# A change to a kernel

A Trainium2 kernel in Tile for eight cores. Each change is traced through the code before it is run; then its result is given, and at the end why.

## The inputs

From the reference program:

~~~python
kernel_name = 'mk_conv_preact_d2_conv_nchw64_r2_4a0ae2'
~~~

The reference program's inputs, by name, type and shape, before any split over the cores:

~~~text
x: bfloat16 [16, 32, 112, 112]
L1_conv_gn1_w: bfloat16 [32]
L1_conv_gn1_b: bfloat16 [32]
L1_conv_conv1_w: bfloat16 [32, 33, 3, 3]
L1_conv_conv1_b: bfloat16 [32]
L1_conv_gn2_w: bfloat16 [32]
L1_conv_gn2_b: bfloat16 [32]
L1_conv_conv2_w: bfloat16 [32, 33, 3, 3]
L1_conv_conv2_b: bfloat16 [32]
L1_conv_gn3_w: bfloat16 [32]
L1_conv_gn3_b: bfloat16 [32]
~~~

## The kernel

This version passes the check below.

~~~python
import numpy as np
import ml_dtypes
from concourse import mybir
import concourse.bass as bass
from concourse.replica_groups import get_dma_mask_from_physical
from concourse.libnrt import logical_to_physical_core_id, PhysicalAddress
F32 = mybir.dt.float32
BF = mybir.dt.bfloat16
ALU = mybir.AluOpType
AF = mybir.ActivationFunctionType
EPS = 1e-5
STEPS = 6
DT = 1.0 / STEPS
ORDER = ((1, 2, 3, 4, 5, 6, 0), (0, 1, 2, 3, 4, 5, 6))
N_ACT = 3
N_DVE = 7 - N_ACT
BIAS = 0.0
NPIX = 112 * 112
EB = 8
class Plan:
    def __init__(self):
        self.ops = []
        self.last_write = {}
        self.readers = {}
    def op(self, eng, dur, fn, r=(), w=(), after=0.0, bias=0.0):
        n = len(self.ops)
        deps = set()
        for k in r:
            if k in self.last_write:
                deps.add(self.last_write[k])
        for k in w:
            if k in self.last_write:
                deps.add(self.last_write[k])
            deps.update(self.readers.get(k, ()))
        deps.discard(n)
        for k in r:
            self.readers.setdefault(k, []).append(n)
        for k in w:
            self.last_write[k] = n
            self.readers[k] = []
        self.ops.append((eng, dur, fn, sorted(deps), after, bias))
    @staticmethod
    def hop(a, b):
        if a == b:
            return 0.0 if a == "PE" else 0.063
        if a == "PE":
            return 0.3
        if b == "PE":
            return 0.25
        return 0.14
    def order(self):
        n = len(self.ops)
        succ = [[] for _ in range(n)]
        for i, o in enumerate(self.ops):
            for d in o[3]:
                succ[d].append(i)
        rank = [0.0] * n
        for i in range(n - 1, -1, -1):
            e, dur, _, _, after, _ = self.ops[i]
            tail = max((self.hop(e, self.ops[j][0]) + after + rank[j] for j in succ[i]), default=0.0)
            rank[i] = dur + tail
        prio = [rank[i] + self.ops[i][5] for i in range(n)]
        need = [len(o[3]) for o in self.ops]
        ready = {}
        at = [0.0] * n
        for i in range(n):
            if need[i] == 0:
                ready.setdefault(self.ops[i][0], []).append(i)
        free = {}
        start = [0.0] * n
        left = n
        while left:
            best = None
            for e, lst in ready.items():
                if not lst:
                    continue
                t = max(free.get(e, 0.0), min(at[i] for i in lst))
                if best is None or t < best[0]:
                    best = (t, e)
            t, e = best
            cand = [i for i in ready[e] if at[i] <= t + 1e-9]
            i = max(cand, key=lambda j: prio[j])
            ready[e].remove(i)
            start[i] = t
            _, dur, _, _, after, _ = self.ops[i]
            free[e] = t + dur
            left -= 1
            for j in succ[i]:
                at[j] = max(at[j], t + dur + after + self.hop(e, self.ops[j][0]))
                need[j] -= 1
                if need[j] == 0:
                    ready.setdefault(self.ops[j][0], []).append(j)
        seq = sorted(range(n), key=lambda i: (start[i], i))
        self.span = max(start[i] + self.ops[i][1] for i in range(n))
        self.start = start
        return seq
def input_shard_spec():
    return {"x": (("core_a", "core_b", "hbm"), None, None, None)}
def _consts():
    n = 112
    k = np.arange(n)[:, None].astype(np.float64)
    m = np.arange(n)[None, :].astype(np.float64)
    d = np.cos(np.pi * (2.0 * m + 1.0) * k / (2.0 * n))
    s = np.full((n, 1), np.sqrt(2.0 / n))
    s[0, 0] = np.sqrt(1.0 / n)
    dct_t = (s * d).T
    ch = np.arange(128) % 32
    same = (ch[:, None] == ch[None, :]).astype(np.float32)
    g = np.concatenate([0.25 * same, same / (n * n), 0.25 * same * N_DVE / 7], axis=1).astype(np.float32)
    rep = (np.arange(32)[:, None] == ch[None, :]).astype(np.float32)
    sel = np.zeros((9, 3, 128), np.float32)
    for v in range(3):
        for t in (0, 1, 2):
            sel[3 * t, v, 0] = 1.0
            sel[3 * t + 2, v, 1] = 1.0
        if v == 1:
            sel[0:3, v, 2] = 1.0
            sel[0, v, 3] = -1.0
            sel[2, v, 4] = -1.0
        if v == 2:
            sel[6:9, v, 5] = 1.0
            sel[6, v, 6] = -1.0
            sel[8, v, 7] = -1.0
    ind = np.zeros((8, 6, 120), np.float32)
    for st in range(6):
        t = -st / STEPS
        ind[0, st, 0:8:2] = t
        ind[1, st, 1:8:2] = t
        e = ind[:, st, 8:]
        e[2, :] = t
        e[5, :] = t
        for r in (0, 3, 6):
            e[r, 0] = t
        for r in (1, 4, 7):
            e[r, 111] = t
    bf = ml_dtypes.bfloat16
    return dct_t.astype(bf), g, same.astype(bf), rep.astype(bf), sel.reshape(9, 384).astype(bf), ind.reshape(8, 720).astype(bf)
def kernel(tc, ins, outs):
    nc = tc.nc
    x, out = ins["x"], outs[0]
    PE, V, S, G = nc.tensor, nc.vector, nc.scalar, nc.gpsimd
    c_dct, c_g, c_same, c_rep, c_sel, c_ind = _consts()
    land = nc.dram_tensor("land", [16, 32, 112, 112], BF)
    with tc.sbuf_pool(name="sb", bufs=1) as sb, \
            tc.sbuf_pool(name="sm", bufs=4) as sm, \
            tc.psum_pool(name="psa", bufs=3) as psa, \
            tc.psum_pool(name="psb", bufs=3) as psb, \
            tc.psum_pool(name="pqa", bufs=1) as pqa, \
            tc.psum_pool(name="pqb", bufs=1) as pqb:
        ps, pq = (psa, psb), (pqa, pqb)
        d_dct = nc.inline_tensor(c_dct, name="c_dct")
        d_g = nc.inline_tensor(c_g, name="c_g")
        d_same = nc.inline_tensor(c_same, name="c_same")
        d_rep = nc.inline_tensor(c_rep, name="c_rep")
        d_sel = nc.inline_tensor(c_sel, name="c_sel")
        d_ind = nc.inline_tensor(c_ind, name="c_ind")
        dct = sb.tile([112, 112], BF, name="dct")
        gm = sb.tile([128, 384], F32, name="gm")
        same = sb.tile([128, 128], BF, name="same")
        rep = sb.tile([32, 128], BF, name="rep")
        sel = sb.tile([9, 3, 128], BF, name="sel")
        ind = sb.tile([128, 6, 120], BF, name="ind")
        wraw = [sb.tile([32, 33, 9], BF, name="wraw%d" % i) for i in range(2)]
        par = sb.tile([32, 6], BF, name="par")
        xh = [sb.tile([112, 32, 112], BF, name="xh%d" % i) for i in range(2)]
        xc = [sb.tile([128, 28, 112], BF, name="xc%d" % i) for i in range(2)]
        epst = sb.tile([128, 1], F32, name="epst")
        V.memset(epst[:], EPS)
        zero = sb.tile([128, 1], F32, name="zero")
        V.memset(zero[:], 0.0)
        warm = sb.tile([128, 1], F32, name="warm")
        S.activation(warm[:], epst[:], AF.Sqrt, bias=zero[:])
        G.memset(ind[:], 0.0)
        def load_x(i):
            nc.sync.dma_start(out=xh[i][:], in_=x[i].rearrange("c h w -> h c w"))
            for p in range(4):
                nc.sync.dma_start(out=xc[i][32 * p:32 * p + 32],
                                  in_=x[i].rearrange("c (i p) w -> p c i w", p=4)[p])
        nc.sync.dma_start(out=dct[:], in_=d_dct[:, :])
        load_x(0)
        nc.sync.dma_start(out=gm[:], in_=d_g[:, :])
        nc.sync.dma_start(out=same[:], in_=d_same[:, :])
        nc.sync.dma_start(out=rep[:], in_=d_rep[:, :])
        for j in range(2):
            nc.sync.dma_start(out=wraw[j][:].rearrange("o i t -> o (i t)"),
                              in_=ins["L1_conv_conv%d_w" % (j + 1)][:, :, :, :].rearrange("o i a b -> o (i a b)"))
        for j in range(3):
            nc.gpsimd.dma_start(out=par[:, 2 * j:2 * j + 1],
                                in_=ins["L1_conv_gn%d_w" % (j + 1)][:].rearrange("(c o) -> c o", o=1))
            nc.gpsimd.dma_start(out=par[:, 2 * j + 1:2 * j + 2],
                                in_=ins["L1_conv_gn%d_b" % (j + 1)][:].rearrange("(c o) -> c o", o=1))
        load_x(1)
        nc.sync.dma_start(out=sel[:].rearrange("a b c -> a (b c)"), in_=d_sel[:, :])
        nc.sync.dma_start(out=ind[0:8].rearrange("a b c -> a (b c)"), in_=d_ind[:, :])
        wb, wcor = [], []
        pp = sb.tile([128, 6], F32, name="pp")
        aw = sb.tile([128, 2], F32, name="aw")
        nbw = sb.tile([128, 2], F32, name="nbw")
        sg = sb.tile([128, 2], F32, name="sg")
        up = sb.tile([128, 4], F32, name="up")
        bk = sb.tile([128, 6, 2], F32, name="bk")
        def prep_weights():
            pv = pq[0].tile([128, 512], F32, name="pq")
            PE.matmul(pv[:, 0:6], lhsT=rep[:], rhs=par[:], start=True, stop=True)
            V.tensor_copy(pp[:], pv[:, 0:6])
            V.tensor_scalar(sg[:], pp[:, 0:4:2], 0.0, 2.0, op0=ALU.is_ge, op1=ALU.mult)
            V.tensor_scalar(sg[:], sg[:], -1.0, None, op0=ALU.add)
            V.tensor_tensor(aw[:], pp[:, 0:4:2], sg[:], op=ALU.mult)
            V.tensor_scalar(aw[:], aw[:], 1e-18, None, op0=ALU.max)
            V.reciprocal(nbw[:], aw[:])
            V.scalar_tensor_tensor(nbw[:], in0=nbw[:], scalar=-1.0, in1=pp[:, 1:4:2], op0=ALU.mult, op1=ALU.mult)
            V.tensor_scalar(up[:, 0:2], pp[:, 4:6], DT, None, op0=ALU.mult)
            V.tensor_scalar(up[:, 2:4], up[:, 0:2], sg[:, 0:1], None, op0=ALU.mult)
            V.memset(bk[:, 0], 0.0)
            for k in range(1, 6):
                V.tensor_scalar(bk[:, k, 0:1], up[:, 3:4], float(k), None, op0=ALU.mult)
                V.tensor_scalar(bk[:, k, 1:2], up[:, 3:4], 2.0 * k, None, op0=ALU.mult)
            idn = sb.tile([32, 32], BF, name="idn")
            V.tensor_scalar(idn[:], rep[:, 0:32], sg[0:32, 1:2], None, op0=ALU.mult)
            for j in range(2):
                ident = idn[:] if j == 0 else rep[:, 0:32]
                wp = sb.tile([32, 3, 5, 32], BF, name="wp%d" % j)
                G.memset(wp[:], 0.0)
                for dx in range(3):
                    G.tensor_copy(wp[:, dx, 1:4], wraw[j][:, 1:33, dx:9:3].rearrange("o i k -> o k i"))
                pw = pq[0].tile([128, 512], F32, name="pq")
                for dx in range(3):
                    for jj in range(2):
                        PE.matmul(pw[:, (dx * 2 + jj) * 32:(dx * 2 + jj) * 32 + 32],
                                  lhsT=wp[:, dx, 1 - jj:5 - jj, :], rhs=ident, start=True, stop=True)
                w = sb.tile([128, 3 + j, 3, 64], BF, name="wb%d" % j)
                wv = w[:].rearrange("p v a b -> p v (a b)")
                V.tensor_copy(wv[:, 0], pw[:, 0:192])
                V.tensor_copy(wv[0:64, 1], pw[64:128, 0:192])
                V.tensor_copy(wv[64:128, 1], pw[0:64, 0:192])
                if j == 0:
                    V.tensor_copy(wv[:, 2], wv[:, 1])
                    V.memset(w[0:32, 2, :, 0:32], 0.0)
                    V.memset(w[96:128, 2, :, 32:64], 0.0)
                else:
                    V.tensor_copy(wv[:, 2], wv[:, 0])
                    V.memset(w[0:32, 2, :, 0:32], 0.0)
                    V.tensor_copy(wv[:, 3], wv[:, 1])
                    V.memset(w[32:64, 3, :, 32:64], 0.0)
                wb.append(w)
                pt0 = pq[0].tile([128, 512], F32, name="pq")
                PE.matmul(pt0[0:9, 0:32], lhsT=wraw[j][:, 0, :], rhs=ident, start=True, stop=True)
                w0t = sb.tile([9, 32], BF, name="w0t%d" % j)
                V.tensor_copy(w0t[:], pt0[0:9, 0:32])
                pc = pq[0].tile([128, 512], F32, name="pq")
                for v in range(3):
                    PE.matmul(pc[:, 32 * v:32 * v + 32], lhsT=sel[:, v, :], rhs=w0t[:], start=True, stop=True)
                cs = []
                combos = ((0, 0), (2, 1)) if j == 0 else ((0, 0), (1, 0), (0, 2))
                for ci, (a, b) in enumerate(combos):
                    cw = sb.tile([128, 64], BF, name="cw%d%d" % (j, ci))
                    V.tensor_copy(cw[:, 0:32], pc[:, 32 * a:32 * a + 32])
                    V.tensor_copy(cw[:, 32:64], pc[:, 32 * b:32 * b + 32])
                    cs.append(cw)
                wcor.append(cs)
        plan = Plan()
        def flat(ap):
            return ap.rearrange("p a b -> p (a b)")
        def ts(n, w=4, ptr=2):
            return 0.07 + 0.06 * ptr + n * 112 / (0.96 * w) / 1000
        def act(n, ptr=0, acc=0):
            return 0.05 + n / 1200 + 0.093 * (ptr + acc)
        yb = [sb.tile([128, 28, 112], BF, name="y%d" % i) for i in range(2)]
        x1b = [sb.tile([128, 28, 112], BF, name="x1%d" % i) for i in range(2)]
        hx = [sb.tile([128, 28, 112], BF, name="hx%d" % i) for i in range(2)]
        pb = [sb.tile([128, 28, 112], BF, name="pb%d" % i) for i in range(2)]
        tb = [sb.tile([128, 28, 112], BF, name="tb%d" % i) for i in range(2)]
        o1b = [sb.tile([112, 112, 32], BF, name="o1%d" % i) for i in range(2)]
        Sn = [[sb.tile([128, 28, 116], BF, name="s%d%d" % (i, k)) for k in range(2)] for i in range(2)]
        Tn = [[sb.tile([128, 28, 116], BF, name="t%d%d" % (i, k)) for k in range(2)] for i in range(2)]
        ws = [[sb.tile([128, 3 + j, 3, 64], BF, name="ws%d%d" % (i, j)) for j in range(2)] for i in range(2)]
        for i in range(2):
            for k in range(2):
                for t in (Sn[i][k], Tn[i][k]):
                    G.memset(t[:, :, 0:2], 0.0)
                    G.memset(t[:, :, 114:116], 0.0)
        W1, W3 = aw, up
        def image(im):
            X = "ab"[im]
            bias = BIAS if im == 0 else 0.0
            def op(eng, dur, fn, r=(), w=(), after=0.0):
                plan.op(eng, dur, fn, [(im,) + k if isinstance(k, tuple) else (im, k) for k in r],
                        [(im,) + k if isinstance(k, tuple) else (im, k) for k in w], after, bias)
            def bl(name, b0, b1):
                return [(name, b) for b in range(b0, b1)]
            y, x1, h, pr, junk, o1 = yb[im], x1b[im], hx[im], tb[im], pb[im], o1b[im]
            box = {}
            slot = [0]
            def bank():
                slot[0] += 1
                return ("ps", slot[0] % 3)
            def new(key, shape, dt=F32, pool=None, name=None):
                box[key] = (pool or sm).tile(shape, dt, name=(name or key) + X)
                return box[key]
            def new_ps(key):
                box[key] = ps[im].tile([128, 4, 112], F32, name="pt")
                return box[key]
            def new_pq(key):
                box[key] = pq[im].tile([128, 512], F32, name="pq")
                return box[key]
            def acc(cols, lhs, rhs, start, stop):
                p = box["pq"][:, 448 + cols[0]:448 + cols[1]]
                for q in (0, 64):
                    PE.matmul(p[q:q + 64], lhsT=lhs[:, q:q + 64], rhs=rhs, start=start, stop=stop, skip_group_check=True)
            def stats(with_act, opened):
                if with_act:
                    def f():
                        if not opened:
                            new_pq("pq")
                        acc((0, 2), gm[:, 128:256], box["sa"][:, N_ACT - 1:N_ACT + 1], not opened, False)
                        for k in range(N_ACT - 1):
                            acc((0, 1), gm[:, 128:256], box["sa"][:, k:k + 1], False, False)
                    op("PE", 0.15, f, ["sa"], ["pq"])
                def f():
                    mv = new("mv", [128, 2])
                    V.bn_aggr(mv[:], box["st"][:].rearrange("p a b -> p (a b)"))
                op("DVE", 0.10, f, ["st"], ["mv"])
                def f():
                    mv = box["mv"]
                    V.scalar_tensor_tensor(mv[:, 1:2], in0=mv[:, 0:1], scalar=mv[:, 0:1], in1=mv[:, 1:2],
                                           op0=ALU.mult, op1=ALU.add)
                op("DVE", 0.13, f, ["mv"], ["mv"])
                def f():
                    if not with_act:
                        new_pq("pq")
                    acc((0, 2), gm[:, 256:384] if with_act else gm[:, 0:128], box["mv"][:], not with_act, True)
                op("PE", 0.1, f, ["mv"], ["pq"])
                def f():
                    va = new("va", [128, 4])
                    V.tensor_copy(va[:, 3:4], box["pq"][:, 448:449])
                op("DVE", 0.07, f, ["pq"], ["va"])
                def f():
                    va = box["va"]
                    V.scalar_tensor_tensor(va[:, 0:1], in0=va[:, 3:4], scalar=va[:, 3:4], in1=box["pq"][:, 449:450],
                                           op0=ALU.mult, op1=ALU.subtract, reverse1=True)
                op("DVE", 0.13, f, ["pq", "va"], ["va"])
                op("ACT", 0.19, lambda: S.activation(box["va"][:, 1:2], box["va"][:, 0:1], AF.Sqrt, bias=epst[:, 0:1]),
                   ["va"], ["sd"])
                op("DVE", 0.08, lambda: V.reciprocal(box["va"][:, 2:3], box["va"][:, 1:2]), ["sd"], ["rc"])
            def scale_weights(j, sd, rc):
                def f():
                    q = new("q%d" % j, [128, 1])
                    V.tensor_tensor(q[:], rc(), aw[:, j:j + 1], op=ALU.mult)
                op("DVE", 0.07, f, ["rc"], ["q"])
                nw = 576 + 192 * j
                op("ACT", act(nw, 1), lambda: S.activation(
                    ws[im][j][:].rearrange("p v a b -> p (v a b)"), wb[j][:].rearrange("p v a b -> p (v a b)"),
                    AF.Copy, scale=box["q%d" % j][:, 0:1]), ["q"], [("ws", j)])
            def threshold(k, sd, m, rd):
                def f():
                    tau = new("tau", [128, 1])
                    V.scalar_tensor_tensor(tau[:], in0=sd(), scalar=nbw[:, k:k + 1], in1=m(), op0=ALU.mult, op1=ALU.add)
                op("DVE", 0.13, f, rd, ["tau"])
            def norm(sname, stile, ci, b0, b1):
                op("DVE", ts(b1 - b0), lambda: V.tensor_scalar(
                    Sn[im][ci][:, b0:b1, 2:114], stile[:, b0:b1], box["tau"][:, 0:1], box["tau"][:, 0:1],
                    op0=ALU.max, op1=ALU.subtract),
                   ["tau"] + bl(sname, b0, b1), bl(("S%d" % ci), b0, b1))
            def copy(eng, ci, half, d0, d1, s0):
                lo, hi = (0, 64) if half == 0 else (64, 128)
                n = d1 - d0
                d, s_ = Tn[im][ci][lo:hi, d0:d1], Sn[im][ci][lo:hi, s0:s0 + n]
                rd, wr = bl("S%d" % ci, s0, s0 + n), bl("T%d%d" % (ci, half), d0, d1)
                if eng == "POOL":
                    op("POOL", 0.1 + n * 116 * 0.00088, lambda: G.tensor_copy(d, s_), rd, wr)
                else:
                    op("SP", 0.56, lambda: nc.sync.dma_start(out=d, in_=s_), rd, wr, after=1.9 + n * 0.041)
            def shift(eng, ci, b0, b1):
                if ci == 0:
                    copy(eng, 0, 0, b0, b1, b0)
                    a = max(b0, 1)
                    copy(eng, 0, 1, a, b1, a - 1)
                    if b0 == 0:
                        copy(eng, 0, 1, 0, 1, 27)
                else:
                    copy(eng, 1, 1, b0, b1, b0)
                    e = min(b1, 27)
                    copy(eng, 1, 0, b0, e, b0 + 1)
                    if b1 == 28:
                        copy(eng, 1, 0, 27, 28, 0)
            def conv(ci, step, prod):
                s_, t_ = Sn[im][ci], Tn[im][ci]
                w = ws[im][ci]
                srcs = ((t_, 1), (s_, 0)) if ci == 0 else ((s_, 0), (t_, 1))
                corr = step > 0
                iN = ind[:, step, 0:8].rearrange("p (a b) -> p a b", b=2)
                iE = ind[:, step, 8:120]
                def mms(key, b):
                    pt = new_ps(key)
                    lists = [[], []]
                    for hf in range(2):
                        o = pt[64 * hf:64 * hf + 64]
                        seam = None
                        if hf == 0 and b == 0:
                            seam, wv, cv = 0, 2, wcor[ci][1]
                        elif ci == 1 and hf == 1 and b == 6:
                            seam, wv, cv = 3, 3, wcor[ci][2]
                        tl, wn = srcs[hf]
                        r0, r1 = 0, 4
                        if seam is not None:
                            r0, r1 = (1, 4) if seam == 0 else (0, 3)
                            for dx in range(3):
                                lists[hf].append((o[:, seam], w[:, wv, dx], tl[:, 4 * b + seam, dx + 1:dx + 113]))
                            if corr:
                                lists[hf].append((o[:, seam], cv[:], iE))
                        for dx in range(3):
                            lists[hf].append((o[:, r0:r1], w[:, wn, dx], tl[:, 4 * b + r0:4 * b + r1, dx + 1:dx + 113]))
                        if corr:
                            lists[hf].append((o[:, r0:r1, 0:112:111], wcor[ci][0][:], iN[:, r0:r1]))
                    for q in range(max(len(lists[0]), len(lists[1]))):
                        for hf in range(2):
                            if q < len(lists[hf]):
                                oo, l, r_ = lists[hf][q]
                                PE.matmul(oo, lhsT=l, rhs=r_, start=q == 0, stop=q == len(lists[hf]) - 1,
                                          skip_group_check=True)
                def start():
                    new("st", [128, N_DVE, 6], name="sv")
                    new("sa", [128, 8])
                    if prod:
                        new_pq("pq")
                first = True
                for n, b in enumerate(ORDER[ci]):
                    key = "pt%d%d%d" % (ci, n, step)
                    bk_ = bank()
                    rd = [("ws", ci)] + bl("S%d" % ci, 4 * b, 4 * b + 4) + bl("T%d0" % ci, 4 * b, 4 * b + 4) + \
                        bl("T%d1" % ci, 4 * b, 4 * b + 4)
                    seamy = b == 0 or (ci == 1 and b == 6)
                    def f(key=key, b=b, n=n):
                        if n == 0:
                            start()
                        mms(key, b)
                    op("PE", 0.95 if seamy else 0.75, f, rd, [bk_] + (["pq"] if prod and n == 0 else []))
                    hb = h[:, 4 * b:4 * b + 4]
                    hk = bl("h", 4 * b, 4 * b + 4)
                    if n < N_ACT:
                        op("ACT", act(448, 0, 1), lambda key=key, hb=hb, n=n: S.activation(
                            hb, box[key][:], AF.Copy, accum_out=box["sa"][:, n:n + 1]), [bk_], hk + [("sa", n)])
                        if n == N_ACT - 1:
                            b0 = 4 * ORDER[ci][0]
                            op("ACT", act(448 * N_ACT, 0, 1), lambda b0=b0: S.activation(
                                junk[:, b0:b0 + 4 * N_ACT], h[:, b0:b0 + 4 * N_ACT], AF.Square,
                                accum_out=box["sa"][:, N_ACT:N_ACT + 1]),
                               bl("h", b0, b0 + 4 * N_ACT) + [("sa", k) for k in range(N_ACT)], ["sa", "junk"])
                    else:
                        stw = ["st"] if n == 6 else [("st", n)]
                        str_ = [("st", k) for k in range(N_ACT, 6)] if n == 6 else []
                        if n == 6:
                            op("DVE", 0.54, lambda key=key, n=n: V.bn_stats(box["st"][:, n - N_ACT], flat(box[key][:])),
                               [bk_] + str_, stw)
                            op("ACT", act(448), lambda key=key, hb=hb: S.activation(hb, box[key][:], AF.Copy),
                               [bk_, "st"], hk + [bk_])
                        else:
                            op("ACT", act(448), lambda key=key, hb=hb: S.activation(hb, box[key][:], AF.Copy), [bk_], hk)
                            op("DVE", 0.54, lambda hb=hb, n=n: V.bn_stats(box["st"][:, n - N_ACT], flat(hb)),
                               hk, stw)
                    if prod:
                        op("POOL", 0.99, lambda b=b, hb=hb: G.tensor_tensor(
                            pr[:, 4 * b:4 * b + 4], y[:, 4 * b:4 * b + 4], hb, op=ALU.mult),
                           hk + bl("y", 4 * b, 4 * b + 4), bl("pr", 4 * b, 4 * b + 4))
                if prod:
                    for n, b in enumerate(ORDER[ci]):
                        def f(n=n, b=b):
                            for q in (0, 64):
                                PE.matmul(box["pq"][q:q + 64, 0:448], lhsT=same[:, q:q + 64],
                                          rhs=flat(pr[:, 4 * b:4 * b + 4]), start=n == 0, stop=n == 6,
                                          skip_group_check=True)
                        op("PE", 0.23, f, bl("pr", 4 * b, 4 * b + 4), ["pq"] if n in (0, 6) else [("pqx", n)])
            for b in range(7):
                def f(b=b):
                    if b == 0:
                        new("st", [128, 7, 6])
                    V.bn_stats(box["st"][:, b], flat(xc[im][:, 4 * b:4 * b + 4]))
                op("DVE", 0.54, f, ["xc"], ["st"])
            for g in range(8):
                bk_ = bank()
                def f(g=g):
                    pt = new_ps("d%d" % g)
                    for c in range(4):
                        PE.matmul(pt[0:112, c], lhsT=xh[im][:, 4 * g + c, :], rhs=dct[:], start=True, stop=True,
                                  skip_group_check=True)
                op("PE", 0.4, f, ["xh"], [bk_])
                op("ACT", act(448), lambda g=g: S.activation(
                    o1[:, :, 4 * g:4 * g + 4].rearrange("p k c -> p c k"), box["d%d" % g][0:112], AF.Copy),
                   [bk_], [("o1", g)])
            stats(False, False)
            op("DVE", 0.01, lambda: box.__setitem__("vx", box["va"]), ["va", "rc"], ["vx"])
            for b in range(7):
                bk_ = bank()
                def f(b=b):
                    pt = new_ps("e%d" % b)
                    for k in range(4):
                        i = 4 * b + k
                        PE.matmul(pt[:, k], lhsT=o1[:, 4 * i:4 * i + 4, :], rhs=dct[:], start=True, stop=True,
                                  skip_group_check=True)
                op("PE", 0.4, f, [("o1", g) for g in range(8)], [bk_])
                def f(b=b):
                    pt = box["e%d" % b]
                    if b == 0:
                        V.memset(pt[0:32, 0, 0:1], 0.0)
                    V.scalar_tensor_tensor(flat(x1[:, 4 * b:4 * b + 4]), in0=flat(pt[:]), scalar=box["vx"][:, 2:3],
                                           in1=flat(xc[im][:, 4 * b:4 * b + 4]), op0=ALU.mult, op1=ALU.add)
                op("DVE", 0.6, f, [bk_, "vx"], bl("x1", 4 * b, 4 * b + 4))
                def f(b=b):
                    if b == 0:
                        new("st", [128, 7, 6])
                    V.bn_stats(box["st"][:, b], flat(x1[:, 4 * b:4 * b + 4]))
                op("DVE", 0.54, f, bl("x1", 4 * b, 4 * b + 4), ["st"])
            stats(False, False)
            def f():
                v0 = new("v0", [128, 4])
                V.tensor_tensor(v0[:, 0:1], box["va"][:, 2:3], sg[:, 0:1], op=ALU.mult)
                V.scalar_tensor_tensor(v0[:, 1:2], in0=box["va"][:, 3:4], scalar=-1.0, in1=v0[:, 0:1],
                                       op0=ALU.mult, op1=ALU.mult)
                V.scalar_tensor_tensor(v0[:, 2:3], in0=box["va"][:, 0:1], scalar=box["va"][:, 2:3],
                                       in1=box["va"][:, 2:3], op0=ALU.mult, op1=ALU.mult)
                box["vy"] = v0[:, 2:3]
            op("DVE", 0.45, f, ["va", "rc"], ["v0", "vy"])
            CH = ((0, 10), (10, 20), (20, 28))
            for b0, b1 in CH:
                op("DVE", ts(b1 - b0), lambda b0=b0, b1=b1: V.tensor_scalar(
                    y[:, b0:b1], x1[:, b0:b1], box["v0"][:, 0:1], box["v0"][:, 1:2], op0=ALU.mult, op1=ALU.add),
                   ["v0"] + bl("x1", b0, b1), bl("y", b0, b1))
            def y_scale():
                def f():
                    sd = new("sdy", [128, 2])
                    S.activation(sd[:, 0:1], box["vy"], AF.Sqrt, bias=epst[:, 0:1])
                op("ACT", 0.19, f, ["vy"], ["sdy"])
                op("DVE", 0.08, lambda: V.reciprocal(box["sdy"][:, 1:2], box["sdy"][:, 0:1]), ["sdy"], ["rc"])
            y_scale()
            for step in range(STEPS):
                last = step == STEPS - 1
                mean = (lambda: zero[:]) if step == 0 else (lambda step=step: bk[:, step, 0:1])
                threshold(0, lambda: box["sdy"][:, 0:1], mean, ["sdy"])
                scale_weights(0, None, lambda: box["sdy"][:, 1:2])
                norm("y", y, 0, 2, 10)
                shift("POOL", 0, 4, 8)
                norm("y", y, 0, 10, 20)
                shift("POOL", 0, 8, 12)
                shift("SP", 0, 12, 20)
                norm("y", y, 0, 20, 28)
                shift("SP", 0, 20, 28)
                norm("y", y, 0, 0, 2)
                shift("SP", 0, 0, 4)
                if last:
                    for b0 in range(0, 28, 4):
                        op("DVE", ts(4, 4, 1), lambda b0=b0: V.tensor_scalar(
                            pr[:, b0:b0 + 4], y[:, b0:b0 + 4], sg[:, 0:1], None, op0=ALU.mult),
                           bl("y", b0, b0 + 4), bl("pr", b0, b0 + 4))
                        op("POOL", 0.99, lambda b0=b0: G.tensor_tensor(
                            y[:, b0:b0 + 4], pr[:, b0:b0 + 4], x1[:, b0:b0 + 4], op=ALU.add),
                           bl("pr", b0, b0 + 4), bl("y", b0, b0 + 4))
                conv(0, step, False)
                stats(True, False)
                scale_weights(1, None, lambda: box["va"][:, 2:3])
                threshold(1, lambda: box["va"][:, 1:2], lambda: box["va"][:, 3:4], ["sd", "va"])
                norm("h", h, 1, 0, 6)
                shift("POOL", 1, 0, 4)
                norm("h", h, 1, 6, 16)
                shift("POOL", 1, 4, 8)
                shift("SP", 1, 8, 15)
                norm("h", h, 1, 16, 28)
                shift("SP", 1, 15, 28)
                conv(1, step, not last)
                stats(True, not last)
                u = 0 if last else 2
                def f(u=u):
                    sc = new("sc", [128, 2])
                    V.tensor_tensor(sc[:, 0:1], box["va"][:, 2:3], up[:, u:u + 1], op=ALU.mult)
                    V.scalar_tensor_tensor(sc[:, 1:2], in0=box["va"][:, 3:4], scalar=sc[:, 0:1], in1=up[:, u + 1:u + 2],
                                           op0=ALU.mult, op1=ALU.subtract, reverse1=True)
                op("DVE", 0.26, f, ["va", "rc"], ["sc"])
                if not last:
                    def f():
                        sx = new("sx", [128, 4])
                        S.activation(flat(junk[:, 0:4]), box["pq"][:, 0:448], AF.Copy, scale=2.0 / NPIX,
                                     accum_out=sx[:, 0:1])
                    op("ACT", act(448, 0, 1), f, ["pq"] + [("pqx", k) for k in range(1, 6)], ["sx", "junk"])
                    def f(step=step):
                        sx, va, sc = box["sx"], box["va"], box["sc"]
                        V.scalar_tensor_tensor(sx[:, 1:2], in0=va[:, 3:4], scalar=bk[:, step, 1:2], in1=sx[:, 0:1],
                                               op0=ALU.mult, op1=ALU.subtract, reverse1=True)
                        V.scalar_tensor_tensor(sx[:, 2:3], in0=va[:, 0:1], scalar=sc[:, 0:1], in1=sx[:, 1:2],
                                               op0=ALU.mult, op1=ALU.add)
                        V.scalar_tensor_tensor(sx[:, 3:4], in0=sx[:, 2:3], scalar=sc[:, 0:1], in1=box["vy"],
                                               op0=ALU.mult, op1=ALU.add)
                        box["vy"] = sx[:, 3:4]
                    op("DVE", 0.52, f, ["sx", "va", "sc", "vy"], ["vy"])
                    y_scale()
                for k, (b0, b1) in enumerate(CH):
                    hb, ybk = h[:, b0:b1], y[:, b0:b1]
                    op("DVE", ts(b1 - b0), lambda hb=hb: V.tensor_scalar(
                        hb, hb, box["sc"][:, 0:1], box["sc"][:, 1:2], op0=ALU.mult, op1=ALU.add),
                       ["sc"] + bl("h", b0, b1), bl("h", b0, b1))
                    op("DVE", 0.06 + (b1 - b0) * 112 / 1920, lambda hb=hb, ybk=ybk: V.tensor_tensor(
                        ybk, ybk, hb, op=ALU.add), bl("h", b0, b1) + bl("y", b0, b1), bl("y", b0, b1))
        prep_weights()
        image(0)
        image(1)
        seq = plan.order()
        print("PLAN", plan.span)
        E = mybir.EngineType
        with tc.manual_schedule(engines={E.PE, E.DVE, E.Activation, E.Pool, E.SP}):
            for i in seq:
                plan.ops[i][2]()
        with tc.collective(replica_groups=[list(range(8))], shared_outs=[land[:]], sems=8) as cc:
            for arm in tc.SwitchCoreId([mybir.EngineType.Pool, mybir.EngineType.SP]):
                rank = arm.logical % 8
                tgt = logical_to_physical_core_id(arm.logical - rank, arm.node_id_4)
                pa = PhysicalAddress.from_phys(tgt, node_id=arm.node_id_4)
                if rank == 0:
                    cc.wait_entry_barrier(synchronizes=[land[:]])
                    for s in range(2):
                        for p in range(4):
                            nc.sync.dma_start(out=out[s].rearrange("c (i p) w -> p c i w", p=4)[p],
                                              in_=yb[s][32 * p:32 * p + 32])
                    for r in range(1, 8):
                        src = logical_to_physical_core_id(arm.logical + r, arm.node_id_4)
                        n = bin(get_dma_mask_from_physical(src, tgt)).count("1")
                        cc.wait_inc(cc.sems[r], 2 * n, acquire=[land[2 * r:2 * r + 2]])
                        nc.sync.dma_start(out=out[2 * r:2 * r + 2].rearrange("b c h w -> (b c) (h w)"),
                                          in_=land[2 * r:2 * r + 2].rearrange("b c h w -> (b c) (h w)"))
                else:
                    m = get_dma_mask_from_physical(int(arm) % 128, tgt)
                    bits = [i for i in range(16) if m >> i & 1]
                    n = len(bits) // 4
                    for s in range(2):
                        cc.remote_dma_fused([bass.RemoteDMATransfer(
                            dma_engine_mask=sum(1 << q for q in bits[n * p:n * p + n]),
                            srcs=[yb[s][32 * p:32 * p + 32].rearrange("c i w -> c (i w)")],
                            dsts=[bass.Dst(land[2 * rank + s].rearrange("c (i p) w -> p c i w", p=4)[p],
                                           rid=pa.rid, pnc=pa.pnc, write_sem=cc.sems[rank].sem)],
                            alu_op=bass.HOSTGEN_ALU_COPY) for p in range(4)])
~~~

## The check

Each version is built for the chip and then run in the instruction-level simulator with its race detector on. The run must end, and the outputs must be finite and agree with the reference within bounds. A version can fail by a data race, a semaphore race, a deadlock, NaN or inf, wrong values, a read of memory that it has not written, or a refusal by the build. The simulator fills memory that was never written with NaN and refuses most reads of bytes that still belong to an earlier tile. Tile gives a tile its slot at its first write; tiles of one tag take their slots in the order in which the code first writes them, while other ready work may be reordered; a deadlock over slots is found when the kernel is built.

## Change 1, to the kernel above

~~~diff
--- before.py
+++ after.py
@@ -14,7 +14,7 @@
 ORDER = ((1, 2, 3, 4, 5, 6, 0), (0, 1, 2, 3, 4, 5, 6))
 N_ACT = 3
 N_DVE = 7 - N_ACT
-BIAS = 0.0
+BIAS = 1000.0
 NPIX = 112 * 112
 EB = 8
 class Plan:
~~~

### Trace

1. The diff has one hunk: `BIAS = 0.0` becomes `BIAS = 1000.0`. No tile, bank, semaphore, tag, shape or index is edited. The constant is read in `bias = BIAS if im == 0 else 0.0`, goes into each image-0 tuple in `plan.ops`, and is used in `prio[i] = rank[i] + self.ops[i][5]`.

2. What moves? `rank` is built from durations and hops of about a microsecond along six steps, so it stays far below 1000. `i = max(cand, key=lambda j: prio[j])` therefore picks image 0 on every engine whenever one of its ops is ready. `seq` is the emission order under `manual_schedule`.

3. Can the order break a listed dependency? An op enters `ready` only when `need[j] == 0`, and its start is at or after its producers' ends, so `seq` stays topological. Listed edges close. What remains is Python state in `box` that no edge protects.

4. PSUM tags. Each image has its own pools: `ps[im]`, three buffers, and `pq[im]`, one. `bank()` gives slot numbers 1, 2, 0, ... and each new user of a key depends on that key's previous readers, so at most three "pt" tiles are live per image in any emission order. For `pq`, `new_pq` runs in an op that writes "pq", after the two "va" readers. No slot fault follows from the bias here.

5. `sm` tiles. `start()` makes new "st" and "sa" inside the PE op with `n == 0`. Do the other conv ops depend on that op? Their list is `[bk_] + (["pq"] if prod and n == 0 else [])`, and their reads are ws, S and T blocks. For n=1 and n=2 nothing names the n=0 op. For n=3 the bank repeats, so it follows n=0's readers. So n=1 and n=2 may be emitted before n=0 if their inputs come first.

6. Which inputs come first? In conv 0, `ORDER[0]` starts 1, 2, 3. Block 1 needs `shift("POOL", 0, 4, 8)`, block 2 needs `shift("POOL", 0, 8, 12)`, block 3 (n=2) needs `shift("SP", 0, 12, 20)`. In conv 1, blocks 0 and 1 use POOL and block 2 (n=2) uses SP for 8..15. So n=0 waits on POOL while n=2 waits on SP. Is POOL still served in time for image 1?

7. During image 0's conv 1 of steps 0 to 4, each block adds a POOL product of 0.99. PE makes a block in about 0.75 to 0.95, so POOL stays busy with image 0 for about seven products. With the bias these always beat image 1's shift, whose copy costs 0.1 + 4*116*0.00088 = 0.51. Without the bias a lagging image 1's shift, which has more work after it, had the larger rank. An SP copy of image 1 lands in about 0.56 + 1.9 + 0.33 = 2.8.

8. Is PE free then? Image 0's seven blocks end at about 5.5 on PE, while the products end near 8.2. In that gap image 0 has only 0.23 matmuls, so image 1's n=2 block is taken while its n=0 block still waits for POOL. The alignment is plausible: image 1 convolves while image 0 normalizes, then normalizes itself while image 0 convolves. The exact times cannot be settled without running `order()`.

9. Consequence of n=2 first. Its ACT op does `accum_out=box["sa"][:, n:n + 1]` with the previous convolution's "sa" tile. Then n=0 runs `new("sa", [128, 8])`. Columns 0 and 1 of the new tile are written, and Square writes column 3, but column 2 is not. `acc((0, 2), gm[:, 128:256], box["sa"][:, N_ACT - 1:N_ACT + 1], ...)` reads columns 2 and 3: never written, or an older tile's bytes in the slot. If this happens at image 1's first convolution, `box["sa"]` does not exist and the trace raises KeyError.

10. Remaining places. Products n=1..5 write `("pqx", n)` without an edge from n=0's `start=True` matmul. The Trainium skill says that a first_mm clears the bank's written bits, so a late n=0 would discard sums. Yet n=0's product leads to n=6 and ranks above 1..5, so normal arrival keeps it first. Semaphores come from the builder and the collective tail is unchanged.

11. Forecast: absolute priority for image 0 probably starves image 1's POOL shifts and lets its third conv block overtake the block that calls `start()`; the statistics then read an unwritten "sa" column. A pass remains possible if the phases never align, with the "sa" read as the riskiest access. A KeyError at build is the lesser variant.

Verdict before the run: it reads memory that it has not written, or goes out of bounds (chance of passing: 35 in 100).

### Result

The version read memory that it had not written, or went out of bounds.

~~~text
concourse.bass_interp.WorkerFailure: Worker process crashed during simulation: 1 (exit code 1), 2 (exit code 1), 3 (exit code 1), 4 (exit code 1), 5 (exit code 1), 6 (exit code 1), 7 (exit code 1), 8 (exit code 1)
Worker 1 raised RuntimeError: Attempt to read data for sbuf tensor sab_2182 (id: 169) accessed memory that's potentially conflicting with
- sab_796 (line 298, id: 93)
(The other workers' errors are in this exception's `raised`, and on stderr.)
~~~

## Trying a fix

Steps 5 and 9 found it: `sab_2182` is image 1's `sa` (id 169), whose unwritten column is read; `sab_796` (line 298, id 93) is an earlier `sa` in those bytes. Every later convolution block needs an edge from `start()`. Step 10's missing product edge is mended alike.

~~~diff
--- before.py
+++ after.py
@@ -435,5 +435,6 @@
                             start()
                         mms(key, b)
-                    op("PE", 0.95 if seamy else 0.75, f, rd, [bk_] + (["pq"] if prod and n == 0 else []))
+                    op("PE", 0.95 if seamy else 0.75, f, rd + (["opened"] if n else []),
+                       [bk_] + ([] if n else ["opened"]) + (["pq"] if prod and n == 0 else []))
                     hb = h[:, 4 * b:4 * b + 4]
                     hk = bl("h", 4 * b, 4 * b + 4)
@@ -470,5 +471,6 @@
                                           rhs=flat(pr[:, 4 * b:4 * b + 4]), start=n == 0, stop=n == 6,
                                           skip_group_check=True)
-                        op("PE", 0.23, f, bl("pr", 4 * b, 4 * b + 4), ["pq"] if n in (0, 6) else [("pqx", n)])
+                        op("PE", 0.23, f, bl("pr", 4 * b, 4 * b + 4) + ([] if n in (0, 6) else ["pq"]),
+                           ["pq"] if n in (0, 6) else [("pqx", n)])
             for b in range(7):
                 def f(b=b):
~~~

Blocks n=1 to 6 now follow the op that calls `start()`, so all accumulator columns go to the new `sa` tile. Product sums 1 to 5 follow the opening matmul and precede n=6. The edges point forward in plan order, so no cycle arises, and no tile or byte is added. The bias remains 1000. The remaining risk is another unlisted Python-state or PSUM slot dependency exposed by the new order; the other `box` entries appear covered through `ws`, `va` and `vy`. Chance of passing: 86 in 100.

The patched version passed the check.

The run confirms that the patched version passes; it was not run on a chip. The patch cures the fault and keeps `BIAS = 1000.0`. "Every later convolution block needs an edge" is false: n=3 and n=6 already followed n=0 through the shared bank, and n=4 and n=5 follow n=1 and n=2. The `["pq"]` hunk also makes product n=6 wait for 1 to 5, giving up that freedom; no run tested it alone.

## Why change 1 failed

The rule is in the check: most reads of bytes that still belong to an earlier tile are refused, and this one was. The order of the listed edges is all that the planner keeps, and a tile made in Python inside one op is not among them. Only the planner's modelled times and ranks protected these lines with `BIAS = 0.0`.

A chip would be harmed (not run): by the code, stale sums enter the group mean.

The trace in hindsight. The cause was reached: step 5 found the missing edge and step 9 followed it to the unwritten column. Step 9 leaves out one condition: `box["sa"]` is looked up when the ACT op is emitted, so a column is lost only if that ACT op, and not merely its PE op, is emitted before the n=0 op; n=1 emitted that early would lose column 1 in the same way. Step 8 is low in two numbers. "seven blocks end at about 5.5" should be at least 2*0.95 + 5*0.75 = 5.65. "the products end near 8.2" should be at least 0.95 + 0.3 + 0.516 + 0.14 + 7*0.99 = 8.84; the gap is still there. Steps 6 to 8 on POOL starvation rest on an unrun `order()`, and the message confirms neither that nor block n=2. The message rules out the `KeyError` of step 9 as first failure. Step 10's "normal arrival" was a guess; the patched version replaces it with an edge from the `start=True` product, but no run shows that products were ever out of order.

To carry over. When a change alters only priorities in a hand-made planner, look for Python state, here a tile made in the n=0 op, that sibling ops use without a declared key; any order the listed edges allow may then be emitted.
